# A change to a kernel

A Trainium2 kernel in raw Bass. Each change is traced through the code before it is run; then its result is given, and at the end why.

## The inputs

From the reference program:

~~~python
kernel_name = 'mk_adj_resnorm_d2_adj_512_050c91'
_drawn_inputs = setup_inputs
def setup_inputs(seed: int = 0):
    np.random.seed(seed)
    _w = jnp.asarray
    def _rec_inputs():
        import jax
        import jax.numpy as jnp
        _gk = jax.random.key(seed)
        x = -0.0002928 + 1 * jax.random.normal(jax.random.fold_in(_gk, 1), (3327, 512), jnp.float32)
        _a = jax.random.bernoulli(jax.random.fold_in(_gk, 2), 0.00961827, (3327, 3327))
        _af = _a.astype(jnp.float32)
        adj = _af
        return x, adj
    x, adj = _rec_inputs()
    def _L0_gnn_setup():
        import jax, jax.numpy as jnp
        import numpy as np
        N = 8192
        D = 512
        L = 2
        NEG_SLOPE = 0.01
        def _gat_layer(x, W, adj):
            proj = x @ W
            Wh, Ws = jnp.split(proj, 2, axis=-1)
            scores = Wh @ Ws.T
            a = jax.nn.softmax(scores, axis=-1) * adj
            out = a @ Wh
            out = out + x
            return jax.nn.leaky_relu(out, NEG_SLOPE)
        key = jax.random.key(seed)
        k1, k2, k3 = jax.random.split(key, 3)
        inputs = jax.random.normal(k1, (N, D), dtype=jnp.float32)
        adj = jax.random.randint(k2, (N, N), 0, 2).astype(jnp.float32)
        W_stack = jax.random.normal(k3, (L, D, 2 * D), dtype=jnp.float32) * (1.0 / np.sqrt(D))
        return {'inputs': inputs, 'adj': adj, 'W_stack': W_stack}
    _L0_gnn_all = _L0_gnn_setup()
    _L0_gnn_in = {k: v for k, v in _L0_gnn_all.items() if k in ('W_stack', )}
    del _L0_gnn_all
    def _L1_gnn_setup():
        import jax, jax.numpy as jnp
        import numpy as np
        def _bin_sign(v):
            return jnp.sign(v)
        def _bin_sign_z(v):
            return jnp.maximum(jnp.sign(v), 0.0)
        key = jax.random.key(seed)
        k1, k2, k3 = jax.random.split(key, 3)
        N, D_IN, D_OUT = (8192, 512, 512)
        x = jax.random.normal(k1, (N, D_IN), dtype=jnp.float32)
        support = jax.random.uniform(k2, (N, N), dtype=jnp.float32)
        weight = jax.random.normal(k3, (D_OUT, D_IN), dtype=jnp.float32)
        return {'x': x, 'support': support, 'weight': weight}
    _L1_gnn_all = _L1_gnn_setup()
    _L1_gnn_in = {k: v for k, v in _L1_gnn_all.items() if k in ('weight', )}
    del _L1_gnn_all
    return {
        "x": x,
        "adj": adj,
        "L0_gnn_W_stack": _L0_gnn_in["W_stack"],
        "L1_gnn_weight": _L1_gnn_in["weight"],
    }
def setup_inputs(seed=0):
    import zlib
    import numpy as np
    out = dict(_drawn_inputs(seed))
    spreads = {}
    factors = {}
    for name, (base, spread) in spreads.items():
        noise = np.random.default_rng([zlib.crc32(name.encode()), seed]).standard_normal(out[name].shape)
        drawn = base * np.exp(spread * noise) if base else spread * noise
        out[name] = jnp.asarray(drawn.astype(out[name].dtype))
    for name, factor in factors.items():
        out[name] = (out[name] * factor).astype(out[name].dtype)
    return out
~~~

## The kernel

This version passes the check below. Parts that the changes do not touch are left out, as marked.

~~~python
import math
from contextlib import ExitStack
import concourse.bass as bass
from concourse import mybir
from concourse.alu_op_type import AluOpType as ALU
ACT = mybir.ActivationFunctionType
F32 = mybir.dt.float32
F32R = mybir.dt.float32r
F16 = mybir.dt.float16
BF16 = mybir.dt.bfloat16
U16 = mybir.dt.uint16
U32 = mybir.dt.uint32
AX_X = mybir.AxisListType.X
REDUCE_MAX = bass.bass_isa.ReduceOp.max
P = 128
# ... lines 16 to 58 left out
        self.base, self.done = t * self.per_tile, 0
    def link(self, instruction):
        self.done += 1
        instruction.then_inc(self.sem, 1)
        self.engine.wait_ge(self.sem, self.base + self.done)
def build(nc, N, x, adj, adj_t, w_stack, weight, out):
    NP, D = x.shape
    T = NP // P
    DC = D // P
    J = T // 2
    LAYERS = w_stack.shape[0]
    assert T == 4 * WIDE + 2 and D == BANK
    with ExitStack() as whole:
        def sem(name):
            return whole.enter_context(nc.semaphore(name))
        def keep(name, shape, dt):
            return whole.enter_context(nc.sbuf_tensor(name, shape, dt))
        kept = {
            "scales": keep("scales", [P, 8], F32),
            "norms2": keep("norms2", [P, T], F32),
            "row_scale": keep("row_scale", [P, T], F32),
            "evict": keep("evict", [P, T], F32),
            "var_eps": keep("var_eps", [P, T], F32),
            "adj_low": keep("adj_low", [P, 2 * J * STEPS], F32),
        }
        sems = {name: sem(name) for name in (
            "w_loaded", "w_peak", "w_peak_all", "w_scale_ready", "w_hi", "w_split", "squared", "norm_peak", "norm_all",
            "norm_filled", "roots_ready", "row_scale_ready", "evict_ready", "x_hi", "x_lo", "rows_made", "rows_copied",
            "keys_summed", "queries_summed", "keys_hi", "keys_lo", "values_hi", "values_lo", "sums_hi", "sums_lo",
            "sums_stored", "products_made", "scores_copied", "scores_read", "shift_ready", "drop_ready", "drop_done",
            "exp_done", "masked", "probs_hi", "probs_split", "mixed", "accumulated", "x_used", "rows_done",
            "adj_checked", "pad_zeroed", "weight_loaded", "negative_made", "signs_made", "signs_turned",
# ... lines 91 to 97 stand in the diff
        centred = nc.dram_tensor("centred", [NP, D], F32, kind="Internal").ap()
        adj_t16 = nc.dram_tensor("adj_t16", list(adj_t.shape), BF16, kind="Internal").ap()
        products_kept = nc.dram_tensor("products_kept", [NP, D], F16, kind="Internal").ap()
        s_rows = nc.dram_tensor("s_rows", [J * P, 4 * D], F16, kind="Internal").ap()
        layer_in = x
        with ExitStack() as s:
            values = s.enter_context(nc.sbuf_tensor("values", [P, T, 2, D], F16))
            keys_t = s.enter_context(nc.sbuf_tensor("keys_t", [P, 2, 7, 2, 2 * WIDE * P], F16))
            keys_last = s.enter_context(nc.sbuf_tensor("keys_last", [P, 2, DC, 2 * P], F16))
            for layer in range(LAYERS):
                last = layer == LAYERS - 1
                layer_out = centred if last else x_mid
                project(nc, sems, layer, layer_in, w_stack, kept, values, keys_t, keys_last, s_rows, T, DC, D)
                attend(nc, sems, layer, layer_in, x, adj, layer_out, kept, values, keys_t, keys_last, s_rows,
                       weight, products_kept, adj_t, adj_t16, N, NP, T, DC, D, last)
                layer_in = x_mid
        binary_layer(nc, sem, centred, products_kept, adj_t, adj_t16, out, kept, T, DC, D)
SCALE, KEY_SCALE_INV2, NEG_INV2, OUT_SCALE, W_SCALE = 0, 1, 2, 3, 4
B12, B11, B21, B22, T1, T2, T3, T4 = range(8)
A11, A12, A21, A22, S1, S2, S3, S4 = range(8)
def project(nc, sems, layer, x_in, w_stack, kept, values, keys_t, keys_last, s_rows, T, DC, D):
    scales, norms2, row_scale, evict = (kept[n] for n in ("scales", "norms2", "row_scale", "evict"))
    (w_loaded, w_peak, w_peak_all, w_scale_ready, w_hi, w_split, squared, norm_peak, norm_all, norm_filled, roots_ready,
     row_scale_ready, evict_ready) = (
        sems[n] for n in ("w_loaded", "w_peak", "w_peak_all", "w_scale_ready", "w_hi", "w_split", "squared",
                          "norm_peak", "norm_all", "norm_filled", "roots_ready", "row_scale_ready", "evict_ready"))
    x_loaded, x_turned = sems["x_loaded"], sems["x_turned"]
    x_hi, x_lo, rows_made, rows_copied, keys_summed, queries_summed = (
        sems[n] for n in ("x_hi", "x_lo", "rows_made", "rows_copied", "keys_summed", "queries_summed"))
    keys_hi, keys_lo, values_hi, values_lo, sums_hi, sums_lo = (
        sems[n] for n in ("keys_hi", "keys_lo", "values_hi", "values_lo", "sums_hi", "sums_lo"))
    keys_turned, sums_stored = sems["keys_turned"], sems["sums_stored"]
    own = sems["project_chain"][layer]
    W2 = w_stack.shape[2]
    H = D // 2
    J = T // 2
    RING, X_RING = 4, 3
    first_pair, first_tile = layer * J, layer * T
# ... lines 136 to 138 left out
    def turn_sem(t):
        return x_turned[(first_tile + t) % RING]
    def load_sem(i):
        return x_loaded[(first_pair + i) % RING]
    def landed_load(i):
        return 16 * ((first_pair + i) // RING + 1)
    with ExitStack() as s:
# ... lines 146 to 165 left out
        with nc.Block() as block:
            @block.sync
            def _(sp):
# ... lines 169 to 179 left out
                def turn_keys(i):
                    if i < J - 1:
                        for half, done in ((HI, keys_hi), (LO, keys_lo)):
                            sp.wait_ge(done, first_pair + i + 1)
                            sp.dma_start_transpose(
                                keys_t[:, half, :, :, i * P:(i + 1) * P].rearrange("p b c n -> p (b c) n"),
                                key_rows[:, half]).then_inc(keys_turned[half], 16)
                    else:
                        for half, done in ((HI, keys_hi), (LO, keys_lo)):
                            sp.wait_ge(done, first_pair + i + 1)
                            for two in (0, 1):
                                sp.dma_start_transpose(
                                    keys_last[:, half, :, two * P:(two + 1) * P],
                                    key_rows[:, half, two * D:(two + 1) * D]).then_inc(keys_turned[half], 16)
# ... lines 194 to 199 left out
                for i in range(J if layer == 0 else RING):
                    load_x(i)
                for i in range(J):
# ... lines 203 to 208 left out
                    if layer > 0 and i + RING < J:
                        load_x(i + RING)
                for i in range(J - 3, J):
                    turn_keys(i)
                    store_sums(i)
                for half in (HI, LO):
                    sp.wait_ge(keys_turned[half], 16 * (J + 1) * (layer + 1))
                sp.wait_ge(sums_stored, 16 * J * (layer + 1))
            @block.gpsimd
            def _(pool):
# ... lines 219 to 245 left out
                for i in range(J):
                    if i < J - 1:
# ... lines 248 to 250 left out
            def _(act):
# ... lines 252 to 260 left out
                def copy_rows(t, side):
# ... lines 262 to 264 left out
                    if side == 0:
# ... lines 266 to 268 left out
                        if i == J - 1 and two == 1:
# ... lines 270 to 281 left out
                def halve_keys(i):
                    act.wait_ge(rows_copied, 4 * (first_pair + i) + 3)
                    used = 4 if i == J - 1 else 7
                    if i < J - 1:
                        act.wait_ge(keys_summed, 4 * (first_pair + i + 1 - layer))
                    if i >= 1:
                        act.wait_ge(keys_turned[HI], 16 * (layer * (J + 1) + i))
# ... lines 289 to 318 left out
                for i in range(J):
# ... lines 320 to 327 left out
                halve_keys(J - 1)
                halve_sums(J - 1)
            @block.vector
            def _(dve):
# ... lines 332 to 341 left out
                def halve_keys(i):
                    used = 4 if i == J - 1 else 7
                    dve.wait_ge(keys_hi, first_pair + i + 1)
                    if i >= 1:
                        dve.wait_ge(keys_turned[LO], 16 * (layer * (J + 1) + i))
# ... lines 347 to 397 left out
                for i in range(J):
                    for two in (0, 1):
                        if i >= 1:
                            (halve_keys, halve_sums)[two](i - 1)
                        if 2 * i + X_RING + two < T:
                            halve_x(2 * i + X_RING + two)
                    halve_values(i)
                halve_keys(J - 1)
                halve_sums(J - 1)
            @block.tensor
            def _(pe):
                def make_rows(t, side):
                    i, two = t // 2, t % 2
                    if i >= 2:
                        pe.wait_ge(rows_copied, 4 * (first_pair + i - 1))
                    out = p_rows[:, i % 2, 2 * two + side]
                    cols = slice(D, 2 * D) if side == 0 else slice(0, D)
                    for c in range(DC):
                        if t == 0 and side == 0:
                            pe.wait_ge(w_split, DC * layer + c + 1)
                        for n, (xh, wh) in enumerate(((HI, HI), (HI, LO), (LO, HI))):
                            last = pe.matmul(out, x_t[:, t % RING, xh * DC + c, :], w16[:, wh, c, cols],
                                             start=(c == 0 and n == 0), stop=(c == DC - 1 and n == 2))
                    last.then_inc(rows_made, 1)
                for t in range(T):
                    pe.wait_ge(turn_sem(t), landed_turn(t))
                    make_rows(t, 0)
                    make_rows(t, 1)
# ... lines 426 to 432 stand in the diff
           weight, products_out, adj_t, adj_t16, N, NP, T, DC, D, last_layer):
    scales, norms2, var_eps, adj_low = (kept[n] for n in ("scales", "norms2", "var_eps", "adj_low"))
    (products_made, scores_copied, scores_read, shift_ready, drop_ready, drop_done, exp_done, masked, probs_hi,
     probs_split, mixed, accumulated, x_used, rows_done, adj_checked, pad_zeroed) = (
        sems[n] for n in ("products_made", "scores_copied", "scores_read", "shift_ready", "drop_ready", "drop_done",
                          "exp_done", "masked", "probs_hi", "probs_split", "mixed", "accumulated", "x_used",
                          "rows_done", "adj_checked", "pad_zeroed"))
    q_ready, adj_loaded, probs_ready = sems["q_ready"], sems["adj_loaded"], sems["probs_ready"]
    row_loaded, first_loaded, stored, own = (
        sems["row_loaded"], sems["first_loaded"], sems["stored"], sems["attend_chain"][layer])
    if last_layer:
        weight_loaded, negative_made, signs_made, signs_turned = (
# ... lines 445 to 451 stand in the diff
    first_pair = layer * J
    first_window = first_pair * STEPS
    windows = J * STEPS
    ADJ_RING, HALF_RING = 3, 3
    passes = ((HI, HI), (HI, LO), (LO, HI))
    def pair_of(w):
        return w // STEPS
    def step_of(w):
        return w % STEPS
    def wide(w):
        return step_of(w) < WIDE
    def key_tiles(w):
        return 4 if wide(w) else 2
    def width(w):
        return key_tiles(w) * P
    def valid(w):
        return min(width(w), N - step_of(w) * COLS)
    def products_before(w):
        return (first_pair + pair_of(w)) * (7 * WIDE + 2) + 7 * step_of(w)
    def copies_before(w):
        return (first_pair + pair_of(w)) * 3 * WIDE + 3 * step_of(w)
    def reads_before(w):
        return (first_pair + pair_of(w)) * (4 * WIDE + 2) + 4 * step_of(w)
    def drops_to(w):
        return (first_pair + pair_of(w)) * (STEPS - 1) + step_of(w)
    def late_tiles(w, *after):
        for u, steps in enumerate(after):
            i = (w - steps) // STEPS - 1
            if 0 <= i < J and (w - steps) % STEPS == 0:
                yield 2 * i + u, u
# ... lines 482 to 493 left out
    uses = 4 if last_layer else 2
    def used(i, n):
        return layer * 2 * J + uses * i + n
    with ExitStack() as s:
# ... lines 498 to 518 left out
        if last_layer:
# ... lines 520 to 524 left out
            product_rows = work[:].rearrange("p u d -> p (u d)").bitcast(F16).rearrange("p (u d) -> p u d", u=2)[:, :, 0:D]
# ... lines 526 to 538 left out
        def queries(i, block, half, c):
            places = {A11: 4 * half, A12: 4 * half + 2, A21: 8 + 4 * half, A22: 8 + 4 * half + 2}
            at = places[block] if block in places else 16 + 8 * half + 2 * (block - S1)
            return q_t[:, (first_pair + i) % 2, at + c, :]
        with nc.Block() as block:
            @block.sync
            def _(sp):
                def turn_queries(i):
                    if i >= 2:
                        sp.wait_ge(products_made, products_before(STEPS * (i - 1)))
                    if last_layer and i == 1:
# ... lines 550 to 556 left out
                def load_adj(w, u):
                    n = unit(w, u)
                    if (w, u) >= (1, 1):
                        sp.wait_ge(masked, n - ADJ_RING + 1)
                        if not last_layer:
                            sp.wait_ge(adj_checked, n - ADJ_RING + 1)
                    t = 2 * pair_of(w) + u
                    at = step_of(w) * COLS
                    sp.dma_start(adj_rows[:, n % ADJ_RING, 0:width(w)],
                                 adj[t * P:(t + 1) * P, at:at + width(w)]).then_inc(adj_loaded[n % ADJ_RING], 16)
                def turn_probs(w, u):
                    sp.wait_ge(probs_split, through(w, u))
                    if w >= LAG:
                        sp.wait_ge(mixed, through(w - LAG, u))
                    sp.dma_start_transpose(probs_t[:, turned_slot(w), u, 0:2 * key_tiles(w)],
                                           halves[:, unit(w, u) % HALF_RING, 0:2 * width(w)]).then_inc(probs_sem(w, u), 16)
                def load_x(i):
                    if i >= 1:
                        sp.wait_ge(x_used, used(i, 0))
                    for u in (0, 1):
                        t = 2 * i + u
                        sp.dma_start(x_rows[:, u], x_in[t * P:(t + 1) * P, :]).then_inc(row_loaded[u], 16)
                def load_first(i, u):
                    t = 2 * i + u
                    sp.wait_ge(x_used, used(i, u + 1))
                    sp.dma_start(x_rows[:, u], x_first[t * P:(t + 1) * P, :]).then_inc(first_loaded[u], 16)
                def store(t):
                    sp.wait_ge(rows_done, layer * T + t + 1)
                    sp.dma_start(rows_out[t * P:(t + 1) * P, :], work[:, t % 2]).then_inc(stored[t % 2], 16)
                def turn_bits(t):
                    sp.wait_ge(above, t + 1)
                    if t >= 1:
                        sp.wait_ge(sign_products, t)
                    sp.dma_start_transpose(bits_t[:], bits[:]).then_inc(bits_turned, 16)
                def store_products(t):
                    sp.wait_ge(products_kept, t + 1)
                    sp.dma_start(products_out[t * P:(t + 1) * P, :], product_rows[:, t % 2]).then_inc(products_stored, 16)
                turn_queries(0)
                load_adj(0, 0)
                load_adj(0, 1)
                load_adj(1, 0)
                if last_layer:
                    sp.dma_start(weight_rows.rearrange("p (r n) -> p r n", n=D),
                                 weight.rearrange("(r p) n -> p r n", p=P)).then_inc(weight_loaded, 16)
                for w in range(windows + STEPS + 2):
                    i, step = pair_of(w), step_of(w)
                    if 0 <= w - 1 < windows:
                        turn_probs(w - 1, 0)
                        if w < windows:
                            load_adj(w, 1)
                        turn_probs(w - 1, 1)
                        if w + 1 < windows:
                            load_adj(w + 1, 0)
                    if last_layer and w == 1:
                        for q in range(DC):
                            sp.wait_ge(signs_made, 1)
                            sp.dma_start_transpose(signs_t[:, :, q * P:(q + 1) * P],
                                                   sign_rows[:, q * D:(q + 1) * D]).then_inc(signs_turned, 16)
                    if step == 2 and i + 1 < J:
                        turn_queries(i + 1)
                    if 1 <= i <= J and step == 0:
                        load_x(i - 1)
                    if last_layer:
# ... lines 620 to 629 stand in the diff
                            store(t)
                for b in (0, 1):
                    sp.wait_ge(stored[b], 16 * J * (layer + 1))
                if last_layer:
                    sp.wait_ge(products_stored, 16 * T)
            @block.tensor
            def _(pe):
                def strassen(w, name, q_block, k_block, first):
                    cols = slice(step_of(w) * 2 * P, (step_of(w) + 1) * 2 * P)
                    for c in range(2):
                        for n, (qh, kh) in enumerate(passes):
                            last = pe.matmul(bank(w, name), queries(pair_of(w), q_block, qh, c),
                                             keys_t[:, kh, k_block, c, cols],
                                             start=(first and c == 0 and n == 0), stop=(c == 1 and n == 2),
                                             skip_group_check=not first)
                    last.then_inc(products_made, 1)
                def plain(w, name, u):
                    for c in range(DC):
                        for n, (qh, kh) in enumerate(passes):
                            last = pe.matmul(bank(w, name), queries(pair_of(w), (A11, A12, A21, A22)[2 * u + c // 2], qh, c % 2),
                                             keys_last[:, kh, c, :],
                                             start=(c == 0 and n == 0), stop=(c == DC - 1 and n == 2))
                    last.then_inc(products_made, 1)
                def mix(w, u, piece):
                    if not 0 <= w < windows:
                        return
                    tiles = key_tiles(w)
                    if piece == 0:
                        if w >= 1:
                            pe.wait_ge(accumulated, through(w - 1, u))
                        pe.wait_ge(probs_sem(w, u), landed_probs(w))
                    for j in range(piece * tiles // 2, (piece + 1) * tiles // 2):
                        for n, (ph, vh) in enumerate(passes):
                            last = pe.matmul(p_out[:, u], probs_t[:, turned_slot(w), u, ph * tiles + j, :],
                                             values[:, 4 * step_of(w) + j, vh, :],
                                             start=(j == 0 and n == 0), stop=(j == tiles - 1 and n == 2))
                    if piece == 1:
                        last.then_inc(mixed, 1)
                def free(w, reads):
                    if w >= 2:
                        pe.wait_ge(scores_read, reads_before(w - 2) + (reads if wide(w - 2) else 2))
                def sign_product(t, w):
                    if t == 0:
                        pe.wait_ge(signs_turned, 16 * DC)
                    pe.wait_ge(bits_turned, 16 * (t + 1))
                    if 0 <= w - LAG - 1 < windows:
                        pe.wait_ge(accumulated, through(w - LAG - 1, 1))
                    if t >= 1:
                        pe.wait_ge(products_kept, t)
                    for c in range(DC):
                        last = pe.matmul(p_out[:, 1], bits_t[:, c, :], signs_t[:, c],
                                         start=(c == 0), stop=(c == DC - 1))
                    last.then_inc(sign_products, 1)
                for w in range(windows + STEPS + 2):
# ... lines 684 to 690 stand in the diff
                        pass
                    elif wide(w):
                        if step == 0:
                            pe.wait_ge(q_ready[b][0], landed_q)
                        free(w, 3)
                        strassen(w, SET_A, A11, B11 - 1, True)
                        free(w, 1)
                        strassen(w, SET_B, A12, B21 - 1, True)
                    else:
                        free(w, 3)
                        plain(w, SET_A, 0)
                    mix(w - LAG, 0, 0)
                    if w < windows and wide(w):
                        if step == 0:
                            pe.wait_ge(q_ready[b][1], landed_q)
                        pe.wait_ge(scores_copied, copies_before(w) + 1)
                        strassen(w, SET_A, S2, T2 - 1, False)
                        free(w, 4)
                        strassen(w, SET_E, S1, T1 - 1, True)
                    mix(w - LAG, 0, 1)
                    if w < windows and wide(w):
                        pe.wait_ge(scores_copied, copies_before(w) + 2)
                        strassen(w, SET_A, S3, T3 - 1, False)
                    elif w < windows:
                        free(w, 4)
                        plain(w, SET_B, 1)
                    for t, at in made_now:
                        pe.wait_ge(products_kept, t + 1)
                    mix(w - LAG, 1, 0)
                    mix(w - LAG, 1, 1)
                    if w < windows and wide(w):
# ... lines 722 to 728 left out
            def _(act):
                def copy_scores(w, n):
                    if not (w < windows and wide(w)):
                        return
                    made, u, odd = ((1, 0, 0), (3, 0, 1), (5, 1, 1))[n]
                    act.wait_ge(products_made, products_before(w) + made)
                    if w >= 2:
                        act.wait_ge(probs_split, through(w - 2, 1))
                    act.activation(quarter(w, u, odd), as_quarter(bank(w, SET_A)), ACT.Copy).then_inc(scores_copied, 1)
                def exps(w):
                    act.wait_ge(shift_ready, first_window + w + 1)
                    if w >= LAG + 1:
                        act.wait_ge(accumulated, through(w - LAG - 1, 1))
                    for u in (0, 1):
                        piece = row[:, slot(w), u, 0:valid(w)]
                        act.activation(piece, piece, ACT.Exp, bias=shift[:, slot(w), u:u + 1],
                                       scale=scales[:, KEY_SCALE_INV2:KEY_SCALE_INV2 + 1],
                                       accum_out=sums[:, sum_slot(w), u:u + 1]).then_inc(exp_done, 1)
                    if step_of(w) > 0:
                        act.wait_ge(drop_ready, drops_to(w))
                        act.activation(factor[:, sum_slot(w)], drop[:, slot(w)], ACT.Exp).then_inc(drop_done, 1)
                def halve(w, u):
                    n = unit(w, u)
                    act.wait_ge(masked, n + 1)
                    if (w, u) >= (1, 1):
                        v, e = (w - 2, 1) if u == 0 else (w - 1, 0)
                        act.wait_ge(probs_sem(v, e), landed_probs(v))
                    act.activation(halves[:, n % HALF_RING, 0:width(w)], row[:, slot(w), u, 0:width(w)],
                                   ACT.Copy, scale=PROB_SCALE).then_inc(probs_hi, 1)
                def keep_product(t):
                    act.wait_ge(sign_products, t + 1)
                    act.wait_ge(stored[t % 2], 16 * (first_pair + t // 2 + 1))
                    act.activation(product_rows[:, t % 2], p_out[:, 1], ACT.Copy).then_inc(products_kept, 1)
# ... lines 762 to 768 stand in the diff
                    copy_scores(w, 1)
                    if 0 <= w - 1 < windows:
                        halve(w - 1, 0)
                        halve(w - 1, 1)
                    copy_scores(w, 2)
            @block.gpsimd
            def _(pool):
                for w in range(windows):
                    if step_of(w) == WIDE and valid(w) < width(w):
                        pool.wait_ge(pad_zeroed, first_pair + pair_of(w) + 1)
                    for u in (0, 1):
                        n = unit(w, u)
                        pool.wait_ge(adj_loaded[n % ADJ_RING], 16 * (n // ADJ_RING + 1))
                        pool.wait_ge(exp_done, n + 1)
# ... lines 783 to 793 stand in the diff
                def read_sum(w, u, odd, name):
                    dve.tensor_tensor_reduce(quarter(w, u, odd), quarter(w, u, odd), as_quarter(bank(w, name)),
                                             1.0, LOWEST, ALU.add, ALU.max,
                                             peaks[:, slot(w), u, 1 - odd:2 - odd]).then_inc(scores_read, 1)
                def read_first(w):
                    dve.wait_ge(scores_copied, copies_before(w) + 1)
                    dve.wait_ge(products_made, products_before(w) + 2)
                    read_sum(w, 0, 0, SET_B)
                def read_second(w):
                    dve.wait_ge(scores_copied, copies_before(w) + 3)
                    dve.wait_ge(products_made, products_before(w) + 5)
                    read_sum(w, 1, 1, SET_E)
                def read_rest(w):
                    if wide(w):
                        dve.wait_ge(products_made, products_before(w) + 6)
                        dve.tensor_scalar(quarter(w, 1, 0), as_quarter(bank(w, SET_A)), 1.0, LOWEST, ALU.mult, ALU.max,
                                          accum_out=peaks[:, slot(w), 1, 1:2]).then_inc(scores_read, 1)
                        dve.wait_ge(products_made, products_before(w) + 7)
                        read_sum(w, 0, 1, SET_E)
                    else:
                        for u, name in ((0, SET_A), (1, SET_B)):
                            dve.wait_ge(products_made, products_before(w) + u + 1)
                            dve.tensor_scalar(row[:, slot(w), u, 0:valid(w)], bank(w, name)[:, 0:valid(w)],
                                              1.0, LOWEST, ALU.mult, ALU.max,
                                              accum_out=peaks[:, slot(w), u, 1:2]).then_inc(scores_read, 1)
                        if valid(w) < width(w):
                            dve.memset(row[:, slot(w), :, valid(w):width(w)], 0.0).then_inc(pad_zeroed, 1)
                def make_shift(w):
                    b, step = slot(w), step_of(w)
                    among = slice(0, 2) if step == 0 else slice(0, 3) if wide(w) else slice(1, 3)
                    dve.wait_ge(scores_read, reads_before(w) + (4 if wide(w) else 2))
# ... lines 825 to 832 left out
                    half = halves[:, n % HALF_RING]
                    dve.wait_ge(probs_hi, n + 1)
                    dve.scalar_tensor_tensor(out=half[:, width(w):2 * width(w)], in0=row[:, slot(w), u, 0:width(w)],
                                             scalar=PROB_SCALE, in1=half[:, 0:width(w)],
                                             op0=ALU.mult, op1=ALU.subtract).then_inc(probs_split, 1)
                def add_total(w):
                    dve.wait_ge(exp_done, through(w, 1))
                    if step_of(w) == 0:
                        chain.link(dve.tensor_copy(total[:], sums[:, sum_slot(w)]))
                    else:
                        dve.wait_ge(drop_done, drops_to(w))
                        chain.link(dve.tensor_tensor(total[:], total[:], factor[:, sum_slot(w)], ALU.mult))
                        chain.link(dve.tensor_tensor(total[:], total[:], sums[:, sum_slot(w)], ALU.add))
                def accumulate(w, u):
                    dve.wait_ge(mixed, through(w, u))
                    if step_of(w) == 0:
                        dve.tensor_copy(acc[:, u], p_out[:, u]).then_inc(accumulated, 1)
                    else:
                        dve.wait_ge(accumulated, through(w - 1, u))
                        dve.scalar_tensor_tensor(out=acc[:, u], in0=acc[:, u], scalar=factor[:, sum_slot(w), u:u + 1],
                                                 in1=p_out[:, u], op0=ALU.mult, op1=ALU.add).then_inc(accumulated, 1)
                def add_rows(i):
                    dve.wait_ge(accumulated, through(STEPS * i + WIDE, 1))
                    chain.link(dve.reciprocal(r[:, 0:2], total[:]))
                    chain.link(dve.tensor_scalar(r[:, 2:4], r[:, 0:2], scales[:, OUT_SCALE:OUT_SCALE + 1], None, ALU.mult))
                    if last_layer and i == 0:
                        dve.wait_ge(signs_turned, 16 * DC)
                    for u in (0, 1):
                        dve.wait_ge(row_loaded[u], 16 * (first_pair + i + 1))
                        if i >= 1:
                            dve.wait_ge(stored[u], 16 * (first_pair + i))
                            if last_layer:
                                dve.wait_ge(products_stored, 16 * (2 * i - 1 + u))
                        dve.scalar_tensor_tensor(out=work[:, u], in0=acc[:, u], scalar=r[:, 2 + u:3 + u],
                                                 in1=x_rows[:, u], op0=ALU.mult, op1=ALU.add).then_inc(x_used, 1)
                def make_y(i, u):
                    t = 2 * i + u
                    g = layer * T + t
                    y = work[:, u]
                    dve.wait_ge(x_used, used(i, u + 1))
                    if not last_layer:
                        dve.scalar_tensor_tensor(out=y, in0=y, scalar=SLOPE, in1=y,
                                                 op0=ALU.mult, op1=ALU.max).then_inc(rows_done, 1)
                        dve.wait_ge(rows_done, g + 1)
                        chain.link(dve.tensor_tensor_reduce(squares[:], y, y, 1.0, 0.0,
                                                            ALU.mult, ALU.add, norms2[:, t:t + 1]))
                    else:
                        chain.link(dve.scalar_tensor_tensor(out=y, in0=y, scalar=SLOPE, in1=y,
                                                            op0=ALU.mult, op1=ALU.max))
                        dve.wait_ge(first_loaded[u], 16 * (i + 1))
                        dve.tensor_tensor(y, y, x_rows[:, u], ALU.add).then_inc(x_used, 1)
                        dve.wait_ge(x_used, used(i, u + 3))
                        chain.link(dve.bn_stats(stats[:, 0:6], y))
                        dve.memset(waited[:], 0.0)
                        chain.link(dve.bn_aggr(stats[:, 6:8], stats[:, 0:6]))
                        chain.link(dve.tensor_scalar(var_eps[:, t:t + 1], stats[:, 7:8], EPS, None, ALU.add))
                        dve.tensor_scalar(y, y, stats[:, 6:7], None, ALU.subtract).then_inc(rows_done, 1)
                        dve.wait_ge(rows_done, g + 1)
                        if t >= 1:
                            dve.wait_ge(bits_turned, 16 * t)
                        dve.tensor_scalar(bits[:], y, 0.0, None, ALU.is_gt).then_inc(above, 1)
                def check_adj(w, u):
                    n = unit(w, u)
                    dve.wait_ge(adj_loaded[n % ADJ_RING], 16 * (n // ADJ_RING + 1))
                    words = adj_rows[:, n % ADJ_RING, 0:width(w)].bitcast(U16).rearrange("p (c two) -> p two c", two=2)
                    dve.reduce_max(adj_low[:, n:n + 1], words[:, 0], AX_X).then_inc(adj_checked, 1)
                def make_signs():
                    dve.wait_ge(weight_loaded, 16)
                    dve.tensor_scalar(negative, weight_rows, 0.0, None, ALU.is_lt).then_inc(negative_made, 1)
                    dve.wait_ge(negative_made, 1)
                    dve.scalar_tensor_tensor(out=sign_rows, in0=weight_rows, scalar=0.0, in1=negative,
                                             op0=ALU.is_gt, op1=ALU.subtract).then_inc(signs_made, 1)
                for w in range(windows + STEPS + 2):
                    i, step = pair_of(w), step_of(w)
                    if 0 <= w - 1 < windows:
                        read_rest(w - 1)
                        make_shift(w - 1)
                    if w < windows and wide(w):
                        read_first(w)
                    if not last_layer and 0 <= w - 1 < windows:
                        check_adj(w - 1, 0)
                        check_adj(w - 1, 1)
                    if last_layer and w == 1:
# ... lines 916 to 932 stand in the diff
    var_eps, adj_low = kept["var_eps"], kept["adj_low"]
    names = ("roots", "rstd_made", "low_bits_found", "low_bits_max",
             "low_bits_ready", "adj_hi_made", "adj_lo_made", "sums_done", "var_made", "std_made",
             "rows_done", "dve_chain", "products_wide")
    (roots, rstd_made, low_bits_found, low_bits_max,
     low_bits_ready, adj_hi_made, adj_lo_made, sums_done, var_made, std_made,
     rows_done, own, products_wide) = (sem(f"{n}_b") for n in names)
    CHUNK = ceil_div(T, 4)
    chunks = [slice(i * CHUNK, min(T, (i + 1) * CHUNK)) for i in range(4)]
    products_loaded = [sem(f"products_loaded{i}_b") for i in range(4)]
    adj_loaded, y_loaded, stored = (
        [sem(f"{n}{b}_b") for b in (0, 1)] for n in ("adj_loaded", "y_loaded", "stored"))
    adj16_loaded = [sem(f"adj16_loaded{r}_b") for r in range(4)]
    LINKS = 5
    with ExitStack() as s:
        def sb(name, shape, dt):
            return s.enter_context(nc.sbuf_tensor(f"{name}_b", shape, dt))
        def ps(name, shape, dt):
            return s.enter_context(nc.psum_tensor(f"{name}_b", shape, dt))
        products = sb("products", [P, T, D], F16)
        products_r = sb("products_r", [P, T, D], F32R)
        root = sb("root", [P, T], F32)
        rstd = sb("rstd", [P, T], F32)
        flag = sb("flag", [P, 2], F32)
        has_low = sb("has_low", [P, 1], mybir.dt.int32)
        adj16 = sb("adj16", [P, 4, T * P], BF16)
        adj_raw = sb("adj_raw", [P, 1, T * P], F32)
        adj_hi = sb("adj_hi", [P, 1, T * P], F32R)
# ... lines 961 to 975 left out
        with nc.Block() as block:
            @block.sync
            def _(sp):
                def load_adj16(t, r):
                    sp.dma_start(adj16[:, r], adj_t16[bass.ds(t * P, P), :]).then_inc(adj16_loaded[r], 16)
                def tiles_of(split):
                    if split:
                        for t, b in row_tiles(sp, T):
                            if from_tile(t, 1):
                                sp.wait_ge(adj_lo_made, t)
                            sp.dma_start(adj_raw[:, 0], adj_t[bass.ds(t * P, P), :]).then_inc(adj_loaded[0], 16)
# ... lines 987 to 1028 left out
            def _(act):
# ... lines 1030 to 1032 left out
                def copy_hi(t):
                    act.wait_ge(adj_loaded[0], 16 * (t + 1))
# ... lines 1035 to 1039 left out
                def tiles_of(split):
                    for t, b in row_tiles(act, T):
# ... lines 1042 to 1046 left out
                        act.dma_start(out[bass.ds(t * P, P), :], y_rows[:, b]).then_inc(stored[b], 16)
# ... lines 1048 to 1050 left out
                for b in (0, 1):
                    act.wait_ge(stored[b], 16 * (T // 2))
            @block.vector
            def _(dve):
# ... lines 1055 to 1064 left out
                def tiles_of(split):
# ... lines 1066 to 1070 left out
                    for t, b in row_tiles(dve, T):
# ... lines 1072 to 1085 left out
                        if from_tile(t, 2):
                            dve.wait_ge(stored[b], landed(t - 2, b))
# ... lines 1088 to 1118 left out
~~~

## The check

Each version is built for the chip and then run in the instruction-level simulator with its race detector on. The run must end, and the outputs must be finite and agree with the reference within bounds. A version can fail by a data race, a semaphore race, a deadlock, NaN or inf, wrong values, a read of memory that it has not written, or a refusal by the build. The simulator fills memory that was never written with NaN and refuses most reads of bytes that still belong to an earlier tile. The race detector takes semaphore waits and drains, with what follows from them, as order. Queue order serves between TensorE's matmuls and transposes, except in the row-tile case below; on another engine it does not order a compute instruction's write after an earlier compute instruction's read, whatever the distance. It also counts as data races, when nothing orders them, two engines on one PSUM bank and 32-partition quadrant, reads included; two matmuls from different row tiles of one tiling mode into one bank and quadrant; and two Pool instructions in which different Q7 cores both read or both write the same 16 partitions, the cores being counted from each operand's start partition. A wait on an engine's compute instruction covers its earlier compute instructions. Most reads of SBUF or PSUM bytes last written under another tensor's name are refused, padding included.

## Change 1, to the kernel above

~~~diff
--- before.py
+++ after.py
@@ -91,7 +91,7 @@
             "above", "bits_turned", "sign_products", "products_kept", "products_stored")}
         sems.update({name: [sem(f"{name}{r}") for r in range(count)] for name, count in (
             ("x_loaded", 4), ("x_turned", 4), ("keys_turned", 2), ("adj_loaded", 3), ("row_loaded", 2), ("first_loaded", 2), ("stored", 2),
-            ("project_chain", LAYERS), ("attend_chain", LAYERS), ("adj_cast", LAYERS))})
+            ("project_chain", LAYERS), ("attend_chain", LAYERS), ("adj_cast", LAYERS - 1))})
         sems["q_ready"] = [[sem(f"q_ready{b}{n}") for n in range(3)] for b in (0, 1)]
         sems["probs_ready"] = [[sem(f"probs_ready{b}{u}") for u in (0, 1)] for b in range(LAG)]
         x_mid = nc.dram_tensor("x_mid", [NP, D], F32, kind="Internal").ap()
@@ -426,7 +426,7 @@
 SET_A, SET_B, SET_E = 0, 1, 2
 STEPS = 7
 WIDE = 6
-CAST_ROWS = 32
+CAST_ROWS = 64
 CAST_STEPS = (0, 2, 4, 6)
 LAG = 3
 def attend(nc, sems, layer, x_in, x_first, adj, rows_out, kept, values, keys_t, keys_last, s_rows,
@@ -445,7 +445,8 @@
             sems[n] for n in ("weight_loaded", "negative_made", "signs_made", "signs_turned"))
         above, bits_turned, sign_products, products_kept, products_stored = (
             sems[n] for n in ("above", "bits_turned", "sign_products", "products_kept", "products_stored"))
-    adj_cast = sems["adj_cast"][layer]
+    else:
+        adj_cast = sems["adj_cast"][layer]
     J = T // 2
     H = D // 2
     COLS = 2 * 2 * P
@@ -620,10 +621,10 @@
                         if 1 <= i <= J and step == 3:
                             load_first(i - 1, 0)
                             load_first(i - 1, 1)
-                        for t, at in late_tiles(w, 4, 6):
+                        for t, at in late_tiles(w, 5, 6):
                             store(t)
                             turn_bits(t)
-                        for t, at in late_tiles(w, 6, 8):
+                        for t, at in late_tiles(w, 7, 8):
                             store_products(t)
                     else:
                         for t, at in late_tiles(w, 3, 4):
@@ -684,7 +685,7 @@
                     i, step = pair_of(w), step_of(w)
                     b = (first_pair + i) % 2
                     landed_q = 16 * ((first_pair + i) // 2 + 1)
-                    made_now = list(late_tiles(w, 6, 8)) if last_layer else []
+                    made_now = list(late_tiles(w, 7, 8)) if last_layer else []
                     for t, at in made_now:
                         sign_product(t, w)
                     if w >= windows:
@@ -762,7 +763,7 @@
                 for w in range(windows + STEPS + 2):
                     i, step = pair_of(w), step_of(w)
                     copy_scores(w, 0)
-                    for t, at in late_tiles(w, 6, 8) if last_layer else ():
+                    for t, at in late_tiles(w, 7, 8) if last_layer else ():
                         keep_product(t)
                     if 0 <= w - 1 < windows:
                         exps(w - 1)
@@ -783,11 +784,12 @@
                         piece = row[:, slot(w), u, 0:width(w)]
                         pool.tensor_tensor(piece, piece, adj_rows[:, n % ADJ_RING, 0:width(w)],
                                            ALU.mult).then_inc(masked, 1)
-                    if step_of(w) in CAST_STEPS:
+                    if not last_layer and step_of(w) in CAST_STEPS:
                         n = (first_pair + pair_of(w)) * len(CAST_STEPS) + CAST_STEPS.index(step_of(w))
                         pool.dma_start(adj_t16[n * CAST_ROWS:(n + 1) * CAST_ROWS, :],
                                        adj_t[n * CAST_ROWS:(n + 1) * CAST_ROWS, :]).then_inc(adj_cast, 16)
-                pool.wait_ge(adj_cast, 16 * J * len(CAST_STEPS))
+                if not last_layer:
+                    pool.wait_ge(adj_cast, 16 * J * len(CAST_STEPS))
             @block.vector
             def _(dve):
                 chain = Chain(dve, own)
@@ -916,17 +918,17 @@
                         make_signs()
                     if i >= 1 and step == 3 and i <= J:
                         add_rows(i - 1)
-                    for t, u in late_tiles(w, 4, 6) if last_layer else late_tiles(w, 3, 4):
+                    for t, u in late_tiles(w, 5, 6) if last_layer else late_tiles(w, 3, 4):
                         make_y(t // 2, u)
                     if 0 <= w - 1 < windows:
                         split(w - 1, 0)
                     if 0 <= w - LAG < windows:
                         add_total(w - LAG)
                         accumulate(w - LAG, 0)
+                    if w < windows and wide(w):
+                        read_second(w)
                     if 0 <= w - 1 < windows:
                         split(w - 1, 1)
-                    if w < windows and wide(w):
-                        read_second(w)
                     if 0 <= w - LAG < windows:
                         accumulate(w - LAG, 1)
 def binary_layer(nc, sem, centred, products_in, adj_t, adj_t16, out, kept, T, DC, D):
~~~

### Trace

1. Hunks in order.
 - `adj_cast` list: `LAYERS` semaphores become `LAYERS - 1`.
 - `CAST_ROWS` 32 → 64: rows per DMA into `adj_t16`.
 - `attend`: `adj_cast` is bound only when `not last_layer`.
 - SP: `store`/`turn_bits` move from offsets (4, 6) to (5, 6), and `store_products` from (6, 8) to (7, 8). These touch `bits`, `bits_t`, `work`, `bits_turned`, `products_stored`.
 - PE: `made_now` moves to (7, 8), which touches `p_out[:, 1]`.
 - ACT: `keep_product` moves to (7, 8).
 - Pool: cast DMAs and their final wait run only when not `last_layer`.
 - DVE: `make_y` moves to (5, 6), and `read_second` moves ahead of `split(w - 1, 1)`.

2. Cast coverage. T = 26, J = 13, LAYERS = 2. `n = (first_pair + pair_of(w)) * 4 + index` in layer 0 runs 0..51, so rows 0..52·64 = 3328 = NP. The first DMA writes rows 0:64, a middle one (n = 25) 1600:1664, the last 3264:3328. Before, two layers gave 104·32 = 3328. The last wait, `16 * J * len(CAST_STEPS)` = 832 = 16·52, matches one layer's increments and is the only printed wait, so no partial count is read. `adj_t16` is next read in `binary_layer`, after layer 0's block ended on that wait. The cast stays on `pool.dma_start`, and the Trainium skill's DMA page ties casting to GpSimd. Every row is written once.

3. Index range. With one semaphore, layer 0 takes `sems["adj_cast"][0]`; layer 1 is `last_layer` and takes the `if` branch. The printed Pool uses are both under `not last_layer`. No unbound name is met.

4. New schedule. `late_tiles(w, 5, 6)` yields tile 2i at w = 7(i+1)+5 and 2i+1 at 7(i+1)+6. Pair 0: w = 12, 13; pair 6: 54, 55; pair 12: 96, 97. Offsets (7, 8) give 14, 15; 56, 57; 98, 99. The loops run to windows+STEPS+2 = 100, so w = 99 is the last trip and all 26 tiles are served on SP, PE, ACT and DVE.

5. Suspicion: does SP hang at w = 13? `turn_bits(1)` has `sp.wait_ge(sign_products, t)` with t = 1, and `sign_product(0)` is now issued by PE only at w = 14. Before, PE issued it at w = 12, ahead of SP's tile 1. So SP stops at its w = 13 until PE opens w = 14. By then SP has issued `turn_probs(12, 0)`, `load_adj(13, 1)`, `turn_probs(12, 1)`, `load_adj(14, 0)` and `store(1)`. PE in w = 13 (step 6) needs `scores_read` of window 11, `accumulated` of window 9 and `probs_sem` of window 10; SP turned those probs at w = 11. At w = 14 `sign_product(0)` needs `bits_turned` 16, from `turn_bits(0)` at SP's w = 12, and `accumulated` through (10, 1), which DVE makes at w = 13. DVE's w = 13 needs `probs_hi` of window 12 from ACT, whose `halve(12, ·)` waits for probs of (10, 1) and (11, 0), both already turned. No input of PE's w = 14 opening lies behind SP's stall, so it resolves.

6. DVE against SP. `make_y(0, 1)` at w = 13 waits `bits_turned` ≥ 16. SP's `turn_bits(0)` at w = 12 needs `above` ≥ 1 from DVE's w = 12, and the turned probs before it need DVE's splits of w = 12; DVE leaves w = 12 without needing tile 0's bits turned. Next pair: `turn_bits(2)` at w = 19 needs `sign_products` ≥ 2, issued at w = 15. Middle pair: tiles 12 and 13 at 54, 55 repeat the pattern. Last pair: `turn_bits(25)` at w = 97 needs PE's w = 98, where `w >= windows` and mixing is over. The chain advances.

7. PSUM `p_out[:, 1]`. At w = 14 `sign_product(0, 14)` waits `accumulated` through (10, 1); the last earlier mix into that bank is mix(10, 1) at PE's w = 13. ACT reads after `sign_products` ≥ 1, and PE waits `products_kept` before `mix(11, 1, 0)`. At w = 98 the guard `0 <= w - LAG - 1 < windows` is false (94 ≥ 91). Is DVE's read of window 90 then ordered? `sign_product(24)` waits `bits_turned`, which follows `above`, which follows `add_rows(12)`, which waits `accumulated` through (90, 1). Ordered.

8. ACT at w = 14: `copy_scores(14, 0)` needs the first product, issued after `sign_product(0)`, then `keep_product(0)` waits that and `stored[0]` (SP's w = 12). Of PE's later needs in w = 14, `scores_copied` +1 and +2 come before and after it without a return dependency. No cycle.

9. `work` and `bits` reuse. `keep_product(t)` overwrites `work[:, t % 2]` after the store landed and after `above`, reached through `bits_turned`. `add_rows(1)` at w = 17 waits `products_stored` 16 for u = 0 and 32 for u = 1; the stores are issued at SP's 14 and 15. Can the 16 be met by store 1's increments? SP puts no completion wait between the two stores, either before or after the change; both are issued before step 3 in each version, so the dependency graph around this wait is the same and the diff adds no competing increment. `bits` is rewritten only after `bits_turned` 16·t, `bits_t` only after `sign_products` t. `stats` is separated by chain waits and `rows_done`.

10. `read_second(w)` ahead of `split(w - 1, 1)`: does it close a loop? It waits `scores_copied` +3 and `products_made` +5. ACT's `copy_scores(w, 2)` follows `halve(w - 1, 1)`, which waits masked and probs of (w-2, 0), not `split(w - 1, 1)`; its own waits are `products_made` +5 and `probs_split` through (w-2, 1). PE's fifth product needs copies 1 and 2, `free` on window w-2 and mix(w-3, 0), whose accumulator predecessor is DVE's w-1. SP, blocked in `turn_probs(w - 1, 1)` meanwhile, has already issued what window w-1 needs. Closes.

11. Data under that move. `scores_read` still counts first, second, then the two of `read_rest`, so the thresholds 1, 3, 4 in `free` keep their meaning. `read_second` touches `quarter(w, 1, 1)` after its ACT copy and a `peaks` column of slot w, not the row of window w-1 that `split` reads. `accumulate(w - 3, 1)` still follows with its own `mixed` and `accumulated` waits. At w = 17 the overwrite of `acc` after `add_rows` is ordered by the chain wait in `add_total`, which covers earlier DVE instructions. The lines of `make_shift` are partly left out, but its place in the order is unchanged.

12. Forecast: a pass is expected. The riskiest new dependence is SP's stall in `turn_bits(2i+1)` for a product PE issues one window later; `pe.wait_ge(bits_turned, 16 * (t + 1))` asks only for tile 2i there, turned one SP trip earlier. Residual risk lies in the left-out lines and in the doubled cast DMA.

Verdict before the run: it passes the check (chance of passing: 87 in 100).

### Result

The version failed with a semaphore race.

~~~text
SemaphoreRace: DVE (I-30894) waits for semaphore $150 products_stored >= 368, which can be met by SP (I-18353) (incremented it to 368) and also by SP (I-18355) (incremented it to 384): on hardware the wait may pass after either.
~~~

## Trying a fix

368 = 16 * 23 is the DVE wait of `add_rows(12)` at u = 0, `16 * (2 * i - 1 + u)`. SP's increment to 368 is `store_products(22)`; the one to 384 is tile 23's. No completion wait separates these stores. Before, tile 22 was stored at w = 90, ahead of `load_x(12)` at 91, and `row_loaded[0]` likely covered it. `late_tiles(w, 7, 8)` moves it to w = 91, behind that load. Earlier pairs still have `halve` waiting on a later transpose; the last has no window 91 to supply it. Tile 23 follows at w = 92, before the wait at w = 94. A repair can stop counting one of two unordered stores. Waiting for both, `32 * i`, does so for every pair and keeps the moved schedule; tile 2i is stored only after `make_y(i, 0)`.

~~~diff
--- before.py
+++ after.py
@@ -865,5 +865,5 @@
                             dve.wait_ge(stored[u], 16 * (first_pair + i))
                             if last_layer:
-                                dve.wait_ge(products_stored, 16 * (2 * i - 1 + u))
+                                dve.wait_ge(products_stored, 32 * i)
                         dve.scalar_tensor_tensor(out=work[:, u], in0=acc[:, u], scalar=r[:, 2 + u:3 + u],
                                                  in1=x_rows[:, u], op0=ALU.mult, op1=ALU.add).then_inc(x_used, 1)
~~~

Both waits of `add_rows(12)` become 384, all 24 stores issued so far, and the 25th is ordered after them through `add_rows`, `make_y` and `products_kept`. No cycle appears: u = 1 already needed 384, and tile 23's store at SP's w = 92 needs nothing from u = 0 of that call. Full counts at the other pairs are 32 * i likewise. What remains is a second fault hidden behind this message, in the last windows or in left-out lines. Chance of passing: 88 in 100.

The patched version passed the check.

The pass bears out that 32 * i cures the fault: each wait counts every store issued so far, so no partial count is left. It was not run on a chip. The change's schedule stays. The price is a little order: `work[:, 0]` itself needs only tile 2i - 2's store, yet its update now waits for tile 2i - 1's too, so that overlap is given up.

## Why change 1 failed

An increment that a wait did not count is safe when ordered after the wait or after the increments counted. Store 23's increment is ordered after neither, and in the changed version nothing that DVE awaits before the wait for 368 shows store 22 complete. The Trainium skill's DMA page adds that two DMAs in flight on one semaphore can fill each other's count. Before the change, `turn_probs(90, ·)` also followed store 22, and `accumulated` rests on those transposes. On a chip the stored data could be corrupted (not run): DVE could overwrite `work[:, 0]`, which `product_rows` aliases, while store 22 still reads it.

The trace in hindsight. Step 9 went wrong. It asked the right question, "Can the 16 be met by store 1's increments?", and closed it because "both are issued before step 3 in each version, so the dependency graph around this wait is the same". It assumed that issue before the wait was all that mattered, and it looked only at i = 1.

Following the last pair would have shown the change. At i = 1, store 0 at w = 14 is followed at w = 15 by `turn_probs(14, 0)`. `halve(15, 1)` waits for that transpose, and `split(15, 1)` at DVE's w = 16 waits for `halve(15, 1)`, before `add_rows(1)` at w = 17. At i = 12 the condition `0 <= w - 1 < windows` holds for the last time at w = 91, where the transposes come before the store, so store 22 has no successor of that kind.

Step 12 therefore ranked SP's stall as the riskiest place and omitted the shared semaphore. The tile schedule in step 4 and the conclusions of steps 5, 6, 8 and 10 that nothing deadlocks agree with the patched version's pass. One number in step 5 is wrong: with the old offset 6 PE issued `sign_product(0)` at w = 13, the same trip as SP's `turn_bits(1)`, not at w = 12; the conclusion there does not rest on it.

To carry over. When a change moves DMAs that share one completion semaphore, check for each partial-count wait, the last loop trips above all, what keeps the uncounted increment from standing in for a counted one. It may be an order between the increments, an order after the wait, or an awaited later DMA on the same rings that shows the counted one complete; such a DMA must still be issued after the counted one.
